# A change to a kernel

A Trainium2 kernel in raw Bass. Each change is traced through the code before it is run; then its result is given, and at the end why.

## The inputs

The reference program's inputs, by name, type and shape:

~~~text
L0_attn_x: float32 [8, 256, 128]
L0_attn_W_qkv: float32 [128, 384]
L0_attn_b_qkv: float32 [384]
L0_attn_A_qkv: float32 [128, 8]
L0_attn_B_qkv: float32 [8, 384]
L0_attn_W_proj: float32 [128, 128]
L0_attn_b_proj: float32 [128]
L0_attn_A_proj: float32 [128, 8]
L0_attn_B_proj: float32 [8, 128]
L0_ffn_weight_fp8: float32 [128, 128]
L0_ffn_bias: float32 [128]
L0_ffn_input_scale: float32 [1]
L0_ffn_weight_scale: float32 [1]
L1_attn_W_in: float32 [128, 512]
L1_attn_conv_w: float32 [256, 1, 4]
L1_attn_conv_b: float32 [256]
L1_attn_W_xproj: float32 [256, 33]
L1_attn_w_dt: float32 [256]
L1_attn_b_dt: float32 [256]
L1_attn_A_log: float32 [256, 16]
L1_attn_D_param: float32 [256]
L1_attn_W_out: float32 [256, 128]
L1_ffn_router_w: float32 [8, 128]
L1_ffn_w1: float32 [8, 128, 512]
L1_ffn_b1: float32 [8, 512]
L1_ffn_w2: float32 [8, 512, 128]
L1_ffn_b2: float32 [8, 128]
~~~

## The kernel

This version passes the check below. Parts that the changes do not touch are left out, as marked.

~~~python
from contextlib import ExitStack
import concourse.bass as bass
from concourse import mybir
F32 = mybir.dt.float32
BF16 = mybir.dt.bfloat16
I32 = mybir.dt.int32
U32 = mybir.dt.uint32
ALU = mybir.AluOpType
ACT = mybir.ActivationFunctionType
AX = mybir.AxisListType.X
P = 128
EPS = 1e-5
HEADS, HD = 16, 8
PAIRS = HEADS // 2
T = 512
TT = T // P
SEQ = 256
NB = T // SEQ
FP8_MAX = 448.0
STATES = 16
TAPS = 4
DB = 2
NC = 4
# ... lines 24 to 34 left out
SLOTS_A = 10
# ... lines 36 to 44 stand in the diff
        self.eng, self.sem, self.base, self.per, self.n = eng, sem, stage * per, per, 0
    def link(self, ins):
        self.n += 1
        ins.then_inc(self.sem, 1)
# ... lines 49 to 55 stand in the diff
    TILES = N // P
# ... lines 57 to 60 left out
    with ExitStack() as ctx:
        def sb(name, shape, dt=F32):
            return ctx.enter_context(nc.sbuf_tensor(name, shape, dt))
        def psum(name, shape=(P, 512), dt=F32):
            return ctx.enter_context(nc.psum_tensor(name, list(shape), dt))
        def sem(name):
            return ctx.enter_context(nc.semaphore(name))
        ident = sb("ident", [P, P])
# ... lines 69 to 71 left out
        wproj = sb("wproj", [P, P])
        aq = sb("aq", [8, P])
        bq = sb("bq", [8, 384])
# ... lines 75 to 85 stand in the diff
        rwT = sb("rwT", [P, EXPERTS])
# ... lines 87 to 92 left out
        mhalf = sb("mhalf", [P, TT])
# ... lines 94 to 96 left out
        def col(n):
            nonlocal NCOL
            a = cols[:, NCOL:NCOL + n]
# ... lines 100 to 106 stand in the diff
        bproj_row = rows[:, P:2 * P]
# ... lines 108 to 113 left out
        vaug = sb("vaug", [P, TT, HEADS, VW])
        mx = [sb(f"mx{n}", [P, 32], BF16) for n in range(2)]
# ... lines 116 to 121 stand in the diff
        otok = sb("otok", [P, TT, P])
# ... lines 123 to 138 stand in the diff
        bcf = sb("bcf", [2 * STATES, T])
        x2 = sb("x2", [P, TT, P])
        xc = sb("xc", [P, DB, T])
        sz = sb("sz", [P, DB, T])
        dlt = sb("dlt", [P, DB, T])
        dx = sb("dx", [P, DB, T])
        brep = [sb(f"brep{n}", [P, NC, T]) for n in range(2)]
        crep = [sb(f"crep{n}", [P, NC, T]) for n in range(2)]
        da = [sb(f"da{n}", [P, NC, T]) for n in range(2)]
# ... lines 148 to 153 stand in the diff
        lge = sb("lge", [P, TT, EXPERTS])
# ... lines 155 to 171 left out
        GF = psum("GF")
        Y = [psum("Y0"), psum("Y1")]
# ... lines 174 to 187 left out
        mrow_in = [sem("mrow_in0"), sem("mrow_in1")]
# ... lines 189 to 197 stand in the diff
        c_in = [sem("c_in0"), sem("c_in1")]
# ... lines 199 to 202 left out
        scanned = sem("scanned")
# ... lines 204 to 210 stand in the diff
        b1_in = sem("b1_in")
# ... lines 212 to 214 left out
        eo_out = [sem("eo_out0"), sem("eo_out1")]
# ... lines 216 to 226 stand in the diff
        def wait_apart(eng, signal, count):
            wait(eng, signal, count)
            eng.sem_inc(passed, 1)
        def is_first(g):
            return isinstance(g, int) and g == 0
# ... lines 232 to 264 left out
        def _(sp):
            def load(signal, *pairs):
                for dst, src in pairs:
                    sp.dma_start(dst, src).then_inc(signal, 16)
            load(wa_in, (wqkv[:], wqkv_in), (aq[:], aqkvT_in[:, 0:P]), (bq[:], aqkvT_in[:, P:]), (cols[:], cols_in),
# ... lines 270 to 276 stand in the diff
                for r in range(SLOTS // P):
                    sp.dma_start(buf[r * P:(r + 1) * P, :], zeros[:]).then_inc(zeroed, 16)
            def load_states(s_, c, which):
                dst, signal = (brep, crep)[which][c % 2], (b_in, c_in)[which][c % 2]
                row = which * STATES + NC * c
                if c >= 2 and which == 0:
                    wait_apart(sp, u_ready, 3 * (8 * s_ + 2 * (c - 1)))
                if c >= 2 and which == 1:
                    wait_apart(sp, h_ready, 2 * (8 * s_ + 2 * (c - 1)))
                sp.dma_start(dst[:], bcd[bass.ds(s_, 1), row:row + NC, :].rearrange("o n t -> o (n t)")
                                 .to_broadcast([P, NC * T]).rearrange("p (n t) -> p n t", n=NC)).then_inc(signal, 16)
# ... lines 288 to 326 left out
            def phase(part, a, f, s_, nxt=None):
# ... lines 328 to 333 left out
                for t, k, n in subslots(part, a, f, s_):
                    if n == 3 and a is not None and k < 8:
                        q = k
                        b, j = q // 4, 2 * (q % 4)
                        sp.wait_ge(mrow_ready, 8 * a + q + 1)
                        for i in range(2):
                            dst = qs[64 * i + STACK:64 * i + STACK + 1, b, j:j + 2, :]
# ... lines 341 to 345 left out
                if nxt is not None:
# ... lines 347 to 353 stand in the diff
            stages(sp, phase, between)
            sp.wait_ge(y_mm, 8 * GROUPS)
            for e in range(EXPERTS):
                w = e % 2
                if e >= 2:
                    sp.wait_ge(e_pe, turn_count(e - 2))
                    sp.dma_start(xe[w], buf[e * CAP:(e + 1) * CAP, :].rearrange("(t p) c -> p t c", p=P)
                                 ).then_inc(tok_in[w], 16)
                    sp.wait_ge(e_pe, down_count(e - 2))
                    sp.wait_ge(e_dve, e - 1)
                sp.dma_start(w1s[w], w1_in[e]).then_inc(we_in[w], 16)
                sp.dma_start(w2s[w], w2_in[e].rearrange("(f p) d -> p f d", p=P)).then_inc(we_in[w], 16)
                sp.dma_start(b2s[w], b2_in[e].partition_broadcast(P)).then_inc(we_in[w], 16)
                if e == 1:
                    sp.wait_ge(scattered, 16 * TILES)
                    for w in range(2):
# ... lines 370 to 376 stand in the diff
        @block.tensor
        def _(pe):
            pe.wait_ge(wa_in, 16 * LOADS_A)
            pe.matmul(E[0][:, 0:384], aq[:], bq[:], start=True, stop=True).then_inc(prep_pe, 1)
            pe.wait_ge(prep_dve, 2)
            def turn(dst, src, n=TT):
                for t in range(n):
                    last = pe.transpose(dst[:, t * P:(t + 1) * P], src[:, t, :], ident[:])
                return last
            def attend_qk(a):
                pe.wait_ge(xT_in, 16 * (a + 1))
                wait(pe, max_read, 32 * a - 1)
# ... lines 389 to 422 left out
            def value_head(a, q, n):
                b, h = q // 4, 4 * (q % 4) + n
                pe.wait_ge(exp_done, 32 * a + 4 * q + n + 1)
                if n == 0:
                    if q == 0:
                        pe.wait_ge(vaug_ready, a + 1)
                    wait(pe, ov_read, 8 * a + q)
# ... lines 430 to 433 left out
            def states_sum(g, st, n, count):
                c, db = st // DB, st % DB
                if count == NC and n % 2 == 0:
                    pe.wait_ge(h_ready, 2 * (8 * g + st) + n // 2 + 1)
# ... lines 438 to 515 stand in the diff
                        pe.matmul(counts[:, v + 1:], ones[:], oh[:, v:v + 1, :].to_broadcast([P, TT - 1 - v, EXPERTS]),
# ... lines 517 to 581 left out
        def _(act):
# ... lines 583 to 605 left out
            def read_values(a, q):
                act.wait_ge(pv_mm, 32 * a + 4 * q + 4)
                if q == 0:
                    wait(act, f_pe, FPE * (a - 1) + 4)
                b = q // 4
                act.copy(oq[:, q % 4, b * SEQ:(b + 1) * SEQ], V[:, 0:SEQ]).then_inc(ov_read, 1)
            def decay(g, st, n):
                c, db = st // DB, st % DB
                if st == 0 and n == 0:
                    act.wait_ge(committed, g + 1)
                if st >= 2 and n == 0:
                    act.wait_ge(scanned, 2 * (8 * g + st - 1))
                last = act.activation(da[st % 2][:, n, :], dlt[:, db, :], ACT.Exp,
# ... lines 619 to 664 stand in the diff
                for t, k, n in subslots(part, a, f, s_):
# ... lines 666 to 673 left out
                    if s_ is not None:
                        if k < 7:
                            decay(s_, k + 1, n)
                    if f is not None:
# ... lines 678 to 692 stand in the diff
            stages(act, phase, between)
            act.wait_ge(b1_in, 16)
            for e in range(EXPERTS):
                act.wait_ge(e_pe, turn_count(e))
                act.copy(xeT[e % 2], (GF, M[1])[e % 2][:, 0:CAP]).then_inc(e_act, 1)
                for f, bank in enumerate((E[0], E[1], M[0], V)):
                    act.wait_ge(e_pe, up_count(e, f))
# ... lines 700 to 705 stand in the diff
            dve.wait_ge(wa_in, 16 * LOADS_A)
            prep.link(dve.tensor_scalar(bqs[:], bqc, HD ** -0.5, None, ALU.mult))
# ... lines 708 to 711 left out
            def prepare_rest():
# ... lines 713 to 715 left out
                dve.wait_ge(w_in, 16 * LOADS)
# ... lines 717 to 721 left out
                prep.link(dve.tensor_scalar(wf[:], wf[:], scales[:, 0:1], scales[:, 1:2], ALU.mult, ALU.mult))
                prep.link(dve.reciprocal(rscale[:], scales[:, 0:1]))
# ... lines 724 to 749 stand in the diff
                    dve.tensor_tensor(qf[:], qf[:], qparts[:, :, 0, :], ALU.subtract).then_inc(q_split, 1)
# ... lines 751 to 755 left out
            def attend_v(a):
                dve.wait_ge(qkv_mm, 3 * a + 3)
                dve.tensor_tensor(vaug[:, :, :, 0:HD], V[:].rearrange("p (t h d) -> p t h d", t=TT, d=HD),
                                  bv_row.rearrange("p (h d) -> p h d", d=HD).unsqueeze(1)
                                  .to_broadcast([P, TT, HEADS, HD]), ALU.add).then_inc(vaug_ready, 1)
# ... lines 761 to 772 left out
            def scan_half(g, st, half):
# ... lines 774 to 777 left out
                dve.tensor_tensor_scan(ub, da[st % 2][:, at, :].rearrange("p n t -> p (n t)"), ub, 0.0,
                                       ALU.mult, ALU.add).then_inc(scanned, 1)
            def gate_half(g, st, half):
# ... lines 781 to 784 left out
                dve.tensor_tensor(u[st % 3][:, at, :], u[st % 3][:, at, :], crep[c % 2][:, at, :], ALU.mult
# ... lines 786 to 807 stand in the diff
                    ch.link(dve.tensor_scalar(qc, qc, -FP8_MAX, None, ALU.max))
                if t == 14:
                    ch.link(dve.tensor_scalar(qm.bitcast(I32), qc.bitcast(I32), 0x7F800000, None, ALU.bitwise_and))
                    ch.link(dve.tensor_scalar(qm, qm, 2.0 ** -6, 1.5 * 2.0 ** 20, ALU.max, ALU.mult))
# ... lines 812 to 845 stand in the diff
                ch.link(dve.scalar_tensor_tensor(dlt[:], pre[:], 0.0, cacc[:], ALU.max, ALU.add))
                dve.tensor_tensor(dx[:], dlt[:], xn[:], ALU.mult)
                dve.tensor_copy(xc[:], xn[:])
                dve.tensor_copy(sz[:], szn[:]).then_inc(committed, 1)
                ch.done()
            def phase(part, a, f, s_, nxt=None):
# ... lines 852 to 854 left out
                bg = back_of(s_) if part == 0 else None
                chb = Chain(dve, c_back, bg, CBACK) if bg is not None else None
                for t, k, n in subslots(part, a, f, s_):
# ... lines 858 to 863 left out
                    if a is not None and n == 3 and k < 8:
# ... lines 865 to 870 stand in the diff
                    chb.done()
                if ch is not None and part == 0:
                    assert ch.n == CSPLIT, ch.n
# ... lines 874 to 891 stand in the diff
                if a is not None:
# ... lines 893 to 899 left out
                    ch.done()
# ... lines 901 to 913 stand in the diff
                    dve.wait_ge(b_pe, BPE * g + 3)
                    ch.link(dve.tensor_copy(lg[:].rearrange("p t e -> p (t e)"), W[:, 0:TT * EXPERTS]))
# ... lines 916 to 927 stand in the diff
                    dve.wait_ge(b_pe, BPE * g + 4)
                    ch.link(dve.tensor_tensor(lge[:], W[:, 0:TT * EXPERTS].rearrange("p (t e) -> p t e", t=TT),
# ... lines 930 to 942 left out
                    dve.tensor_copy(sidx[:], pos).then_inc(b_dve, 1)
            stages(dve, phase, between)
            for e in range(EXPERTS):
# ... lines 946 to 950 left out
                dve.tensor_tensor(ye[w], Y[w][:, 0:CAP].rearrange("p (t c) -> p t c", c=P),
                                  b2s[w].unsqueeze(1).to_broadcast([P, ST, P]), ALU.add).then_inc(e_dve, 1)
# ... lines 953 to 967 stand in the diff
            pool.memset(zeros[:], 0.0).then_inc(consts, 1)
            pool.memset(ident[:], 0.0).then_inc(consts, 1)
            pool.memset(ones[:], 1.0).then_inc(consts, 1)
            pool.memset(mhalf[:], -0.5).then_inc(consts, 1)
# ... lines 972 to 975 left out
            pool.affine_select(out=ident[:], in_=ident[:], compare_op=ALU.not_equal, fill=1.0, base=0,
                               pattern=[[-1, P]], channel_multiplier=1).then_inc(consts, 1)
# ... lines 978 to 986 stand in the diff
# ... lines 987 to 989 left out
                    if st == 2:
                        wait(pool, b_pe, BPE * (g - 1) + 1)
                    if st >= 3:
                        pool.wait_ge(y_mm, 8 * g + st - 2)
                pool.tensor_tensor(u[st % 3][:, at, :], brep[c % 2][:, at, :],
                                   dx[:, db, :].unsqueeze(1).to_broadcast([P, 2, T]), ALU.mult).then_inc(u_ready, 1)
# ... lines 996 to 999 left out
            def fold(g, st):
                pool.wait_ge(h_ready, 2 * (8 * g + st + 1))
                ub = u[st % 3]
                pool.tensor_tensor(ub[:, 0:2, :], ub[:, 0:2, :], ub[:, 2:4, :], ALU.add).then_inc(a_ready, 1)
            def front(g, t):
                if t == 3:
# ... lines 1006 to 1019 stand in the diff
                for t in range(TT):
                    pool.indirect_dma_start(buf, bass.IndirectOffsetOnAxis(ap=sidx[:, t:t + 1], axis=0),
                                            x3[:, t, :], None).then_inc(scattered, 16)
            def phase(part, a, f, s_, nxt=None):
                bg = back_of(s_) if part == 0 else None
# ... lines 1025 to 1028 left out
                for t, k, n in subslots(part, a, f, s_):
# ... lines 1030 to 1036 stand in the diff
                        if n in (1, 2) and k < 7:
# ... lines 1038 to 1040 left out
                    if bg is not None and t == 9:
                        scatter(bg)
                    if bg is not None and t == SPLIT - 1:
# ... lines 1044 to 1050 stand in the diff
            for e in range(EXPERTS):
# ... lines 1052 to 1056 left out
            for g in range(GROUPS + 1):
                if g < GROUPS:
                    for t in range(g * TT, (g + 1) * TT):
                        pool.indirect_dma_start(yall[:, t, :], None, eo,
# ... lines 1061 to 1067 stand in the diff
    from concourse.bass_utils import run_bass_kernel_spmd as run
    a = {k: np.asarray(v) for k, v in inputs.items()}
    x = a["L0_attn_x"]
    B, S, C = x.shape
    flat = x.reshape(B * S, C)
    by_block = lambda v: v.reshape(DB, P, -1).transpose(1, 0, 2).reshape(P, -1)
    bq = a["L0_attn_b_qkv"]
    arrays = {
        "xT": flat.T, "x": flat,
# ... lines 1077 to 1084 stand in the diff
        "win": a["L1_attn_W_in"], "wx": a["L1_attn_W_xproj"], "wout": a["L1_attn_W_out"],
# ... lines 1086 to 1102 left out
~~~

## The check

Each version is built for the chip and then run in the instruction-level simulator with its race detector on. The run must end, and the outputs must be finite and agree with the reference within bounds. A version can fail by a data race, a semaphore race, a deadlock, NaN or inf, wrong values, a read of memory that it has not written, or a refusal by the build. The simulator fills memory that was never written with NaN and refuses most reads of bytes that still belong to an earlier tile. The race detector takes semaphore waits and drains, with what follows from them, as order. Queue order serves between TensorE's matmuls and transposes, except in the row-tile case below; on another engine it does not order a compute instruction's write after an earlier compute instruction's read, whatever the distance. It also counts as data races, when nothing orders them, two engines on one PSUM bank and 32-partition quadrant, reads included; two matmuls from different row tiles of one tiling mode into one bank and quadrant; and two Pool instructions in which different Q7 cores both read or both write the same 16 partitions, the cores being counted from each operand's start partition. A wait on an engine's compute instruction covers its earlier compute instructions. Most reads of SBUF or PSUM bytes last written under another tensor's name are refused, padding included.

## Change 1, to the kernel above

~~~diff
--- before.py
+++ after.py
@@ -36,9 +36,10 @@
 SLOTS_F = 10
 SPLIT = JOBS - 4
 SLOTS_S = 9
+TAIL = 35
 STEPS_B = 12
 CONSTS = 8
-CFRONT, CSPLIT, CCOMMIT, CBACK = 19, 17, 1, 20
+CFRONT, CSPLIT, CCOMMIT, CBACK = 13, 13, 1, 19
 STACK = len(QPARTS) * HD
 class Chain:
     def __init__(self, eng, sem, stage, per):
@@ -49,7 +50,7 @@
         self.eng.wait_ge(self.sem, self.base + self.n)
     def done(self):
         assert self.n == self.per, (self.n, self.per)
-def layers(nc, xT_in_d, x_in_d, wqkv_in, aqkvT_in, wproj_in, aprojT_in, rows_in, cols_in, wfp8T_in, scales_in,
+def layers(nc, xT_in_d, x_in_d, wqkv_in, aqkvT_in, wproj_in, aprojT_in, rows_in, conv_in, cols_in, wfp8T_in, scales_in,
            win_in, wx_in, wout_in, rwT_in, w1_in, b1c_in, w2_in, b2_in, buf, eo, parts, bcd, out):
     N = x_in_d.shape[0]
     GROUPS = N // T
@@ -75,11 +76,12 @@
         ap_ = sb("ap_", [8, P])
         bp = sb("bp", [8, P])
         rows = sb("rows", [P, 3 * P + 2 * P])
-        cols = sb("cols", [P, 2 + DB * (TAPS + 3 + STATES)])
+        cols = sb("cols", [P, 2 + DB * (3 + STATES)])
         wf = sb("wf", [P, P])
         scales = sb("scales", [P, 2])
         rscale = sb("rscale", [P, 1])
         win = sb("win", [P, 4 * P])
+        wconv = sb("wconv", [P, TAPS, DB * P])
         wx = sb("wx", [P, DB, 33])
         wd = sb("wd", [P, DB, DB * P])
         wout = sb("wout", [P, DB, P])
@@ -100,7 +102,6 @@
             NCOL += n
             return a
         bqc, bkc = col(1), col(1)
-        convw = col(DB * TAPS)
         convb, dpar, bdt = col(DB), col(DB), col(DB)
         alog = col(DB * STATES)
         bv_row = rows[:, 0:P]
@@ -116,6 +117,7 @@
         mrow = [sb(f"mrow{n}", [32, P], BF16) for n in range(2)]
         probs = sb("probs", [P, 4, 2, SEQ])
         qf = sb("qf", [P, 2, T])
+        conv_rows = probs[:, 0:2].rearrange("p a k t -> p (a k t)")
         oq = sb("oq", [P, 4, T])
         xtok = sb("xtok", [P, TT, P])
         rden = sb("rden", [P, TT, HEADS])
@@ -123,16 +125,14 @@
         oT = sb("oT", [P, T])
         x1 = sb("x1", [P, TT, P])
         x2n = sb("x2n", [P, TT, P])
-        res = sb("res", [P, TT, P])
-        st6 = sb("st6", [P, TT, 6])
-        mv = sb("mv", [P, TT, 2])
-        vpe = sb("vpe", [P, TT])
-        rstd = sb("rstd", [P, TT])
+        norms = [[sb(f"{what}{n}", [P, TT] + rest) for what, rest in
+                  (("st6", [6]), ("mv", [2]), ("vpe", []), ("negmean", []), ("rstd", []), ("shift", []))]
+                 for n in range(2)]
         pre = sb("pre", [P, DB, T])
         qc, qm = pre[:, 0, :], pre[:, 1, :]
         x2T = sb("x2T", [P, T])
         xq = x2T[:]
-        xpad = sb("xpad", [P, DB, NB, SEQ + TAPS - 1])
+        x2pad = sb("x2pad", [P, NB, SEQ + TAPS - 1])
         cacc = sb("cacc", [P, DB, T])
         xn = sb("xn", [P, DB, T])
         szn = sb("szn", [P, DB, T])
@@ -148,6 +148,7 @@
         u = [sb(f"u{n}", [P, NC, T]) for n in range(3)]
         yg = u[2][:, 0:DB, :]
         x3 = sb("x3", [P, TT, P])
+        res4 = [brep[1][:, n, :].rearrange("p (t c) -> p t c", c=P) for n in range(2)]
         x3T = x2T
         x3all = sb("x3all", [P, TILES, P])
         lg = sb("lg", [P, TT, EXPERTS])
@@ -189,9 +190,10 @@
         qk_mm, exp_done, pv_mm = sem("qk_mm"), sem("exp_done"), sem("pv_mm")
         ov_read = sem("ov_read")
         f_pe, f_act, f_dve, f_pool = sem("f_pe"), sem("f_act"), sem("f_dve"), sem("f_pool")
-        FPE, FACT, FDVE, FPOOL = 16, 12, 9, 2
+        FPE, FACT, FDVE, FPOOL = 16, 14, 6, 2
         varf_ready, rstdf_ready = sem("varf_ready"), sem("rstdf_ready")
         varb_ready, rstdb_ready = sem("varb_ready"), sem("rstdb_ready")
+        powf, powb = sem("powf"), sem("powb")
         committed = sem("committed")
         bc_out = sem("bc_out")
         b_in = [sem("b_in0"), sem("b_in1")]
@@ -204,7 +206,7 @@
         y_mm = sem("y_mm")
         y_in = sem("y_in")
         b_pe, b_act, b_dve = sem("b_pe"), sem("b_act"), sem("b_dve")
-        BPE, BACT, BDVE = 4, 3, 5
+        BPE, BACT, BDVE = 4, 4, 4
         scattered = sem("scattered")
         c_att, c_front, c_back = sem("c_att"), sem("c_front"), sem("c_back")
         c_commit = sem("c_commit")
@@ -216,11 +218,11 @@
         e_pe, e_act, e_dve = sem("e_pe"), sem("e_act"), sem("e_dve")
         EPE, EACT = 2 + FB, 1 + FB
         gathered = [sem(f"gathered{g}") for g in range(GROUPS)]
-        z_dve = sem("z_dve")
+        z_act = sem("z_act")
         out_done = sem("out_done")
         block = ctx.enter_context(nc.Block())
-        LOADS_A, LOADS = 5, 9
-        PREP_DVE = 17
+        LOADS_A, LOADS = 5, 10
+        PREP_DVE = 18
         def wait(eng, signal, count):
             if not isinstance(count, int) or count > 0:
                 eng.wait_ge(signal, count)
@@ -270,7 +272,7 @@
                  (rows[:], rows_in.partition_broadcast(P)))
             def load_rest():
                 load(w_in, (wproj[:], wproj_in), (ap_[:], aprojT_in[:, 0:P]), (bp[:], aprojT_in[:, P:]),
-                     (wf[:], wfp8T_in), (scales[:], scales_in.partition_broadcast(P)), (win[:], win_in),
+                     (wf[:], wfp8T_in), (scales[:], scales_in.partition_broadcast(P)), (win[:], win_in), (conv_rows, conv_in.partition_broadcast(P)),
                      (wx[:], wx_in.rearrange("(b p) n -> p b n", p=P)),
                      (wout[:], wout_in.rearrange("(b p) n -> p b n", p=P)), (rwT[:], rwT_in))
                 sp.wait_ge(consts, CONSTS)
@@ -347,7 +349,7 @@
                     store_part(nxt, 0)
                     store_part(nxt, 1)
                 if f is not None and part == 1:
-                    sp.wait_ge(f_act, FACT * f + 8)
+                    sp.wait_ge(f_act, FACT * f + 10)
                     sp.dma_start(bcd[bass.ds(f, 1), :, :].rearrange("o n t -> (o n) t"), bcf[:]).then_inc(bc_out, 16)
                 if nxt is not None:
                     store_part(nxt, 2)
@@ -370,7 +372,7 @@
                         sp.dma_start(xe[w], buf[w * CAP:(w + 1) * CAP, :].rearrange("(t p) c -> p t c", p=P)
                                      ).then_inc(tok_in[w], 16)
             for g in range(GROUPS):
-                sp.wait_ge(z_dve, g + 1)
+                sp.wait_ge(z_act, g + 1)
                 sp.dma_start(out[g * T:(g + 1) * T, :].rearrange("(t p) c -> p t c", p=P),
                              x3all[:, g * TT:(g + 1) * TT, :]).then_inc(out_done, 16)
             sp.wait_ge(out_done, 16 * GROUPS)
@@ -438,78 +440,86 @@
                 if count < NC and n == 0:
                     pe.wait_ge(a_ready, 8 * g + st + 1)
                     if st == 1:
-                        wait(pe, b_dve, BDVE * (g - 1) + 5)
+                        wait(pe, b_dve, BDVE * (g - 1) + 4)
                 last = pe.matmul(Y[db][:], ident[:], u[st % 3][:, n, :], start=(c == 0 and n == 0),
                                  stop=(c == CHUNKS - 1 and n == count - 1), skip_group_check=True)
                 if n == count - 1:
                     last.then_inc(y_mm, 1)
             def front(g, t):
                 F, A, D = FPE * g, FACT * g, FDVE * g
-                if t in (0, 1, 2, 3):
-                    tt = t
+                if t < 4:
                     if t == 0:
                         wait(pe, ov_read, 8 * (g + 1))
                         wait(pe, f_act, A)
                     else:
-                        pe.wait_ge(f_dve, D + tt)
-                    turn(GF, oq[:, :, tt * P:(tt + 1) * P]).then_inc(f_pe, 1)
-                if t == 4:
+                        pe.wait_ge(f_dve, D + t)
+                    turn(GF, oq[:, :, t * P:(t + 1) * P]).then_inc(f_pe, 1)
+                if t == 5:
                     pe.wait_ge(f_dve, D + 4)
                     turn(GF, otok).then_inc(f_pe, 1)
-                if t == 6:
+                if t == 7:
                     pe.wait_ge(f_act, A + 1)
-                    for m in range(TT):
-                        last = pe.matmul(GF[:, m * P:(m + 1) * P], oT[:, m * P:(m + 1) * P], wproj[:],
-                                         start=True, stop=True)
+                    pe.wait_ge(f_pool, FPOOL * g + 1)
+                    product_and_rest(GF, oT, wproj, xtok).then_inc(f_pe, 1)
+                if t == 12:
+                    pe.wait_ge(f_act, A + 2)
+                    turn(GF, x1).then_inc(f_pe, 1)
+                if t == 17:
+                    pe.wait_ge(f_dve, D + 5)
+                    pe.wait_ge(f_pool, FPOOL * g + 2)
+                    product_and_rest(GF, xq, wf, xtok).then_inc(f_pe, 1)
+                if t == 22:
+                    pe.wait_ge(f_act, A + 3)
+                    turn(GF, x2n).then_inc(f_pe, 1)
+                if t in (23, 24):
+                    db = t - 23
+                    pe.wait_ge(f_act, A + 4 + db)
+                    for k in range(TAPS):
+                        last = pe.matmul(GF[:].rearrange("p (b t) -> p b t", b=NB), wconv[:, k, db * P:(db + 1) * P],
+                                         x2pad[:, :, k:k + SEQ], start=(k == 0), stop=(k == TAPS - 1))
                     last.then_inc(f_pe, 1)
-                if t == 12:
-                    pe.wait_ge(f_dve, D + 5)
-                    turn(GF, x1).then_inc(f_pe, 1)
-                if t == 16:
-                    pe.wait_ge(f_dve, D + 6)
-                    for m in range(TT):
-                        last = pe.matmul(GF[:, m * P:(m + 1) * P], xq[:, m * P:(m + 1) * P], wf[:],
-                                         start=True, stop=True)
-                    last.then_inc(f_pe, 1)
-                if t == 22:
-                    pe.wait_ge(f_dve, D + 7)
-                    turn(GF, x2n).then_inc(f_pe, 1)
-                if t in (24, 26, 28, 30):
-                    n = (t - 24) // 2
-                    pe.wait_ge(f_act, A + 2 + n)
-                    pe.matmul(GF[:], win[:, n * P:(n + 1) * P], x2T[:], start=True, stop=True
-                              ).then_inc(f_pe, 1)
-                if t == 33:
-                    pe.wait_ge(f_act, A + 7)
+                if t in (25, 26):
+                    db = t - 25
+                    pe.wait_ge(f_act, A + 6 + db)
+                    pe.matmul(GF[:].rearrange("p (b t) -> p b t", b=NB), win[:, (DB + db) * P:(DB + db + 1) * P],
+                              x2pad[:, :, TAPS - 1:], start=True, stop=True).then_inc(f_pe, 1)
+                if t == 28:
+                    pe.wait_ge(f_act, A + 9)
                     for eb in range(DB):
                         last = pe.matmul(GF[0:32, :], wx[:, eb, 1:33], xn[:, eb, :], start=(eb == 0), stop=(eb == 1))
                     last.then_inc(f_pe, 1)
-                if t in (35, 37):
-                    db = (t - 35) // 2
-                    pe.wait_ge(f_act, A + 8 + db)
+                if t in (29, 30):
+                    db = t - 29
+                    pe.wait_ge(f_act, A + 10 + db)
                     for eb in range(DB):
                         last = pe.matmul(GF[:], wd[:, eb, db * P:(db + 1) * P], xn[:, eb, :],
                                          start=(eb == 0), stop=(eb == 1))
                     last.then_inc(f_pe, 1)
+            def product_and_rest(dst, xT_, w, rest):
+                for m in range(TT):
+                    pe.matmul(dst[:, m * P:(m + 1) * P], xT_[:, m * P:(m + 1) * P], w[:], start=True, stop=False)
+                    last = pe.matmul(dst[:, m * P:(m + 1) * P], ident[:], rest[:, m, :], start=False, stop=True)
+                return last
             def back(g, t, W):
                 if t == 0:
                     pe.wait_ge(b_dve, BDVE * g + 1)
                     for m in range(TT):
                         for db in range(DB):
-                            last = pe.matmul(W[:, m * P:(m + 1) * P], yg[:, db, m * P:(m + 1) * P], wout[:, db, :],
-                                             start=(db == 0), stop=(db == 1))
+                            pe.matmul(W[:, m * P:(m + 1) * P], yg[:, db, m * P:(m + 1) * P], wout[:, db, :],
+                                      start=(db == 0), stop=False)
+                        last = pe.matmul(W[:, m * P:(m + 1) * P], ident[:], x2[:, m, :], start=False, stop=True)
                     last.then_inc(b_pe, 1)
                 if t == 4:
-                    pe.wait_ge(b_dve, BDVE * g + 2)
+                    pe.wait_ge(b_act, BACT * g + 1)
                     turn(W, x3).then_inc(b_pe, 1)
                 if t == 5:
-                    pe.wait_ge(b_act, BACT * g + 1)
+                    pe.wait_ge(b_act, BACT * g + 2)
                     for m in range(TT):
                         last = pe.matmul(W[:, m * 8:(m + 1) * 8], x3T[:, m * P:(m + 1) * P], rwT[:],
                                          start=True, stop=True)
                     last.then_inc(b_pe, 1)
                 if t == 8:
-                    pe.wait_ge(b_dve, BDVE * g + 4)
+                    pe.wait_ge(b_dve, BDVE * g + 3)
                     counts = W[:, 0:TT * EXPERTS].rearrange("p (t e) -> p t e", t=TT)
                     pe.matmul(counts, tri[:], oh[:], start=True, stop=False, skip_group_check=True)
                     for v in range(TT - 1):
@@ -619,46 +629,59 @@
                                       scale=aneg[:, db, NC * c + n:NC * c + n + 1])
                 if n == NC - 1:
                     last.then_inc(da_ready, 1)
+            def norm_apply(norm, signal, count, src, dst):
+                act.wait_ge(signal, count)
+                rstd, shift = norm[4], norm[5]
+                for t in range(TT):
+                    last = act.activation(dst[:, t, :], src[:, t, :], ACT.Identity, bias=shift[:, t:t + 1],
+                                          scale=rstd[:, t:t + 1])
+                return last
+            def tiles(bank):
+                return bank[:].rearrange("p (t c) -> p t c", c=P)
             def front(g, t):
                 F = FPE * g
                 if t == 5:
                     act.wait_ge(f_pe, F + 5)
                     act.copy(oT[:], GF[:]).then_inc(f_act, 1)
-                if t == 23:
+                if t == 11:
+                    norm_apply(norms[0], rstdf_ready, 2 * g + 1, tiles(GF), x1).then_inc(f_act, 1)
+                if t == 21:
+                    norm_apply(norms[0], rstdf_ready, 2 * g + 2, tiles(GF), x2n).then_inc(f_act, 1)
+                if t == 22:
                     act.wait_ge(f_pe, F + 9)
-                    act.copy(x2T[:], GF[:]).then_inc(f_act, 1)
-                if t in (25, 27):
-                    db = (t - 25) // 2
+                    act.copy(x2pad[:, :, TAPS - 1:], GF[:].rearrange("p (b t) -> p b t", b=NB)).then_inc(f_act, 1)
+                if t in (23, 24):
+                    db = t - 23
                     act.wait_ge(f_pe, F + 10 + db)
-                    act.copy(xpad[:, db, :, TAPS - 1:], GF[:].rearrange("p (b t) -> p b t", b=NB)
-                             ).then_inc(f_act, 1)
-                if t in (29, 31):
-                    db = (t - 29) // 2
+                    act.activation(cacc[:, db, :], GF[:], ACT.Identity, bias=convb[:, db:db + 1]).then_inc(f_act, 1)
+                if t in (25, 26):
+                    db = t - 25
                     act.wait_ge(f_pe, F + 12 + db)
                     act.copy(szn[:, db, :], GF[:]).then_inc(f_act, 1)
-                if t == 32:
-                    act.wait_ge(f_act, FACT * g + 6)
+                if t == 27:
+                    act.wait_ge(f_act, FACT * g + 8)
                     act.activation(szn[:], szn[:], ACT.Silu)
-                    act.wait_ge(f_dve, FDVE * g + 8)
                     act.activation(xn[:], cacc[:], ACT.Silu).then_inc(f_act, 1)
-                if t == 34:
+                if t == 28:
                     act.wait_ge(f_pe, F + 14)
                     act.copy(bcf[:], GF[0:32, :]).then_inc(f_act, 1)
-                if t in (36, 38):
-                    db = (t - 36) // 2
+                if t in (29, 30):
+                    db = t - 29
                     act.wait_ge(f_pe, F + 15 + db)
                     act.activation(pre[:, db, :], GF[:], ACT.Identity, bias=bdt[:, db:db + 1]).then_inc(f_act, 1)
-                if t == 39:
-                    act.wait_ge(f_dve, FDVE * g + 9)
+                if t == 32:
+                    act.wait_ge(f_dve, FDVE * g + 6)
                     act.activation(cacc[:], cacc[:], ACT.Exp).then_inc(f_act, 1)
-                    act.wait_ge(f_act, FACT * g + 11)
+                    act.wait_ge(f_act, FACT * g + 13)
                     act.activation(cacc[:], cacc[:], ACT.Ln, bias=1.0).then_inc(f_act, 1)
             def back(g, t, W):
+                if t == 3:
+                    norm_apply(norms[1], rstdb_ready, g + 1, tiles(W), x3).then_inc(b_act, 1)
                 if t == 4:
                     act.wait_ge(b_pe, BPE * g + 2)
                     act.copy(x3T[:], W[:]).then_inc(b_act, 1)
                 if t == 6:
-                    act.wait_ge(b_dve, BDVE * g + 3)
+                    act.wait_ge(b_dve, BDVE * g + 2)
                     act.activation(lge[:], lg[:], ACT.Exp).then_inc(b_act, 1)
                     act.copy(x3all[:, bass.ds(g * TT, TT), :], x3[:]).then_inc(b_act, 1)
             def phase(part, a, f, s_, nxt=None):
@@ -678,15 +701,14 @@
                         front(f, t)
                     if back_of(s_) is not None:
                         back(back_of(s_), t, Y[1] if a is not None else M[1])
+                    if f is not None and TAIL <= t < TAIL + NC:
+                        decay(f, 0, t - TAIL)
                     if nxt is not None and JOBS <= t < JOBS + 3:
                         attend_pre(nxt, t - JOBS)
             def between(a, g, f):
                 if is_first(a):
                     for step in range(3):
                         attend_pre(a, step)
-                if f is not None:
-                    for n in range(NC):
-                        decay(f, 0, n)
                 if g is not None and f is None:
                     for t in range(STEPS_B):
                         back(g, t, M[1])
@@ -700,6 +722,9 @@
                     if e >= 1 and f == 0:
                         act.wait_ge(e_pe, down_count(e - 1))
                     act.activation(hT[f], bank[:, 0:CAP], ACT.Gelu, bias=b1c[:, e, f:f + 1]).then_inc(e_act, 1)
+            for g in range(GROUPS):
+                norm_apply(norms[1], rstdb_ready, GROUPS + g + 1, res4[g % 2], x3all[:, g * TT:(g + 1) * TT, :]
+                           ).then_inc(z_act, 1)
         @block.vector
         def _(dve):
             prep = Chain(dve, prep_dve, 0, PREP_DVE)
@@ -724,26 +749,26 @@
                 prep.link(dve.tensor_copy(key8[:], key8i[:]))
                 prep.link(dve.tensor_copy(dump[:], dumpi[:]))
                 prep.link(dve.memset(carry[:], 0.0))
-                prep.link(dve.memset(xpad[:], 0.0))
+                prep.link(dve.memset(x2pad[:], 0.0))
+                prep.link(dve.tensor_tensor(wconv[:], conv_rows.rearrange("p (k c) -> p k c", k=TAPS),
+                                            win[:, 0:DB * P].unsqueeze(1).to_broadcast([P, TAPS, DB * P]), ALU.mult))
                 dve.wait_ge(prep_pe, 2)
                 prep.link(dve.scalar_tensor_tensor(wproj[:], GF[:, 0:P], 2.0, wproj[:], ALU.mult, ALU.add))
                 prep.done()
-            def norm_stats(ch, ready):
+            def norm_stats(norm, src, ch, ready):
+                st6, mv, vpe, negmean = norm[:4]
                 for t in range(TT):
-                    last = dve.bn_stats(st6[:, t, :], res[:, t, :])
+                    last = dve.bn_stats(st6[:, t, :], src[:, t, :])
                 ch.n += 1
                 last.then_inc(ch.sem, 1)
                 wait_apart(dve, ch.sem, ch.base + ch.n)
                 for t in range(TT):
                     last = dve.bn_aggr(mv[:, t, :], st6[:, t, :])
                 ch.link(last)
+                dve.tensor_scalar(negmean[:], mv[:, :, 0], -1.0, None, ALU.mult)
                 dve.tensor_scalar(vpe[:], mv[:, :, 1], EPS, None, ALU.add).then_inc(ready, 1)
-            def norm_apply(signal, count, dst):
-                dve.wait_ge(signal, count)
-                for t in range(TT):
-                    last = dve.tensor_scalar(dst[:, t, :], res[:, t, :], mv[:, t, 0:1], rstd[:, t:t + 1],
-                                             ALU.subtract, ALU.mult)
-                return last
+            def tiles(bank):
+                return bank[:].rearrange("p (t c) -> p t c", c=P)
             def attend_split(a, step):
                 if step == 0:
                     dve.wait_ge(q_read, 4 * a + 3)
@@ -786,22 +811,16 @@
                                   ).then_inc(h_ready, 1)
             def front(g, t, ch):
                 F, A, D = FPE * g, FACT * g, FDVE * g
-                flat = lambda a: a.rearrange("p t c -> p (t c)")
-                if t in (0, 1, 2, 3):
-                    tt = t
-                    dve.wait_ge(f_pe, F + tt + 1)
+                if t < 4:
+                    dve.wait_ge(f_pe, F + t + 1)
                     v = GF[:].rearrange("p (h w) -> p h w", w=VW)
-                    ch.link(dve.reciprocal(rden[:, tt, :], v[:, :, HD]))
-                    dve.tensor_tensor(otok[:, tt, :].rearrange("p (h d) -> p h d", d=HD), v[:, :, 0:HD],
-                                      rden[:, tt, :].unsqueeze(2).to_broadcast([P, HEADS, HD]), ALU.mult
+                    ch.link(dve.reciprocal(rden[:, t, :], v[:, :, HD]))
+                    dve.tensor_tensor(otok[:, t, :].rearrange("p (h d) -> p h d", d=HD), v[:, :, 0:HD],
+                                      rden[:, t, :].unsqueeze(2).to_broadcast([P, HEADS, HD]), ALU.mult
                                       ).then_inc(f_dve, 1)
-                if t == 7:
+                if t == 8:
                     dve.wait_ge(f_pe, F + 6)
-                    dve.wait_ge(f_pool, FPOOL * g + 1)
-                    ch.link(dve.tensor_tensor(flat(res[:]), GF[:], flat(xtok[:]), ALU.add))
-                    norm_stats(ch, varf_ready)
-                if t == 11:
-                    norm_apply(rstdf_ready, 2 * g + 1, x1).then_inc(f_dve, 1)
+                    norm_stats(norms[0], tiles(GF), ch, varf_ready)
                 if t == 13:
                     dve.wait_ge(f_pe, F + 7)
                     ch.link(dve.tensor_scalar(qc, GF[:], rscale[:, 0:1], FP8_MAX, ALU.mult, ALU.min))
@@ -812,34 +831,20 @@
                 if t == 15:
                     ch.link(dve.tensor_tensor(qc, qc, qm, ALU.add))
                     dve.tensor_tensor(xq, qc, qm, ALU.subtract).then_inc(f_dve, 1)
-                if t == 17:
+                if t == 18:
                     dve.wait_ge(f_pe, F + 8)
-                    dve.wait_ge(f_pool, FPOOL * g + 2)
-                    ch.link(dve.tensor_tensor(flat(res[:]), GF[:], flat(xtok[:]), ALU.add))
-                    norm_stats(ch, varf_ready)
-                if t == 21:
-                    norm_apply(rstdf_ready, 2 * g + 2, x2n).then_inc(f_dve, 1)
-                if t in (26, 27, 28, 29, 30):
-                    for db in range(DB):
-                        k = t - 26 - db
-                        if not 0 <= k < TAPS:
-                            continue
-                        if k == 0:
-                            dve.wait_ge(f_act, A + 3 + db)
-                        src = xpad[:, db, :, k:k + SEQ]
-                        dst = cacc[:, db, :].rearrange("p (b t) -> p b t", b=NB)
-                        w = convw[:, db * TAPS + k:db * TAPS + k + 1]
-                        if k == 0:
-                            last = dve.tensor_scalar(dst, src, w, convb[:, db:db + 1], ALU.mult, ALU.add)
-                        else:
-                            last = dve.scalar_tensor_tensor(dst, src, w, dst, ALU.mult, ALU.add)
-                    if t < 30:
-                        ch.link(last)
-                    else:
-                        last.then_inc(f_dve, 1)
-                if t == 38:
-                    dve.wait_ge(f_act, A + 10)
+                    norm_stats(norms[0], tiles(GF), ch, varf_ready)
+                if t == 31:
+                    dve.wait_ge(f_act, A + 12)
                     dve.scalar_tensor_tensor(cacc[:], pre[:], -1.0, pre[:], ALU.mult, ALU.min).then_inc(f_dve, 1)
+            def y_out(g):
+                dve.wait_ge(y_mm, 8 * (g + 1))
+                for db in range(DB):
+                    last = dve.scalar_tensor_tensor(yg[:, db, :], xc[:, db, :], dpar[:, db:db + 1], Y[db][:],
+                                                    ALU.mult, ALU.add)
+                last.then_inc(y_in, 1)
+                dve.wait_ge(y_in, g + 1)
+                dve.tensor_tensor(yg, yg, sz[:], ALU.mult).then_inc(b_dve, 1)
             def commit(f):
                 ch = Chain(dve, c_commit, f, CCOMMIT)
                 dve.wait_ge(f_act, FACT * (f + 1))
@@ -865,6 +870,12 @@
                         max_rows(a, k)
                     if bg is not None:
                         back(bg, t, Y[1] if a is not None else M[1], chb, s_)
+                    if s_ is not None and t == TAIL - 1:
+                        y_out(s_)
+                    if f is not None and t == TAIL:
+                        commit(f)
+                        if is_first(f):
+                            dve.tensor_copy(x2[:], x2n[:])
                     if nxt is not None and t - JOBS in (1, 3):
                         attend_split(nxt, (t - JOBS) // 2)
                 if chb is not None:
@@ -874,18 +885,6 @@
                 if ch is not None and part == 1:
                     ch.done()
             def between(a, g, f):
-                if g is not None:
-                    dve.wait_ge(y_mm, 8 * (g + 1))
-                    for db in range(DB):
-                        last = dve.scalar_tensor_tensor(yg[:, db, :], xc[:, db, :], dpar[:, db:db + 1], Y[db][:],
-                                                        ALU.mult, ALU.add)
-                    last.then_inc(y_in, 1)
-                    dve.wait_ge(y_in, g + 1)
-                    dve.tensor_tensor(yg, yg, sz[:], ALU.mult).then_inc(b_dve, 1)
-                if f is not None:
-                    commit(f)
-                    if g is None:
-                        dve.tensor_copy(x2[:], x2n[:])
                 if is_first(a):
                     attend_split(a, 0)
                     attend_split(a, 1)
@@ -901,13 +900,9 @@
             def back(g, t, W, ch, f):
                 if t == 1:
                     dve.wait_ge(b_pe, BPE * g + 1)
-                    ch.link(dve.tensor_tensor(res[:].rearrange("p t c -> p (t c)"), W[:],
-                                              x2[:].rearrange("p t c -> p (t c)"), ALU.add))
-                    norm_stats(ch, varb_ready)
+                    norm_stats(norms[1], tiles(W), ch, varb_ready)
                     if f is not None:
                         dve.tensor_copy(x2[:], x2n[:])
-                if t == 3:
-                    norm_apply(rstdb_ready, g + 1, x3).then_inc(b_dve, 1)
                 top, total, prob, kmax, pos, first, kept, slot = (r4[:, n, :] for n in range(8))
                 wide = lambda a: a.unsqueeze(2).to_broadcast([P, TT, EXPERTS])
                 if t == 5:
@@ -916,12 +911,12 @@
                     ch.link(dve.tensor_reduce(top, lg[:], AX, ALU.max))
                     dve.tensor_tensor(lg[:], lg[:], wide(top), ALU.subtract).then_inc(b_dve, 1)
                 if t == 7:
-                    dve.wait_ge(b_dve, BDVE * g + 3)
+                    dve.wait_ge(b_dve, BDVE * g + 2)
                     ch.link(dve.scalar_tensor_tensor(oh[:], lg[:], 0.0, key8[:], ALU.is_ge, ALU.mult))
                     ch.link(dve.tensor_reduce(kmax, oh[:], AX, ALU.max))
                     dve.tensor_tensor(oh[:], key8[:], wide(kmax), ALU.is_equal).then_inc(b_dve, 1)
                 if t == 8:
-                    dve.wait_ge(b_act, BACT * g + 2)
+                    dve.wait_ge(b_act, BACT * g + 3)
                     ch.link(dve.tensor_reduce(total, lge[:], AX, ALU.add))
                     ch.link(dve.reciprocal(prob, total))
                     dve.tensor_scalar(first, kmax, -float(CAP), float(CAP * EXPERTS), ALU.mult, ALU.add)
@@ -953,15 +948,17 @@
             for g in range(GROUPS):
                 ch = Chain(dve, c_back, 0, CBACK * GROUPS + 4 * (g + 1))
                 ch.n = CBACK * GROUPS + 4 * g
+                res = res4[g % 2]
+                if g >= 2:
+                    dve.wait_ge(z_act, g - 1)
                 mine = x3all[:, g * TT:(g + 1) * TT, :]
                 got = yall[:, g * TT:(g + 1) * TT, :]
                 dve.wait_ge(gathered[g], 16 * TT)
                 dve.wait_ge(b_act, BACT * GROUPS)
                 ch.link(dve.tensor_tensor(got, got, gate[:, g * TT:(g + 1) * TT].unsqueeze(2)
                                           .to_broadcast([P, TT, P]), ALU.mult))
-                ch.link(dve.tensor_tensor(res[:], got, mine, ALU.add))
-                norm_stats(ch, varb_ready)
-                norm_apply(rstdb_ready, GROUPS + g + 1, mine).then_inc(z_dve, 1)
+                ch.link(dve.tensor_tensor(res, got, mine, ALU.add))
+                norm_stats(norms[1], res, ch, varb_ready)
                 ch.done()
         @block.gpsimd
         def _(pool):
@@ -978,9 +975,12 @@
             pool.affine_select(out=tri[:], in_=ones[:], compare_op=ALU.is_ge, fill=0.0, base=0,
                                pattern=[[1, P]], channel_multiplier=-1).then_inc(consts, 1)
             assert CONSTS == 8
-            def power(ready, signal, count):
+            def power(norm, ready, own, signal, count):
+                vpe, negmean, rstd, shift = norm[2:]
                 pool.wait_ge(ready, count)
-                pool.tensor_tensor(rstd[:], vpe[:], mhalf[:], ALU.pow).then_inc(signal, 1)
+                pool.tensor_tensor(rstd[:], vpe[:], mhalf[:], ALU.pow).then_inc(own, 1)
+                pool.wait_ge(own, count)
+                pool.tensor_tensor(shift[:], negmean[:], rstd[:], ALU.mult).then_inc(signal, 1)
             def increments(g, st, half):
                 c, db, at = st // DB, st % DB, slice(2 * half, 2 * half + 2)
                 if half == 0:
@@ -1006,14 +1006,14 @@
                     pool.wait_ge(x_in, 16 * (g + 1))
                     pool.tensor_tensor(xtok[:], xtok[:], bproj_row.unsqueeze(1).to_broadcast([P, TT, P]), ALU.add
                                        ).then_inc(f_pool, 1)
-                if t == 8:
-                    power(varf_ready, rstdf_ready, 2 * g + 1)
+                if t == 9:
+                    power(norms[0], varf_ready, powf, rstdf_ready, 2 * g + 1)
                 if t == 13:
-                    pool.wait_ge(f_dve, FDVE * g + 5)
+                    pool.wait_ge(f_act, FACT * g + 2)
                     pool.tensor_tensor(xtok[:], x1[:], bff_row.unsqueeze(1).to_broadcast([P, TT, P]), ALU.add
                                        ).then_inc(f_pool, 1)
-                if t == 18:
-                    power(varf_ready, rstdf_ready, 2 * g + 2)
+                if t == 19:
+                    power(norms[0], varf_ready, powf, rstdf_ready, 2 * g + 2)
             def scatter(g):
                 wait_apart(pool, b_dve, BDVE * (g + 1))
                 pool.wait_ge(zeroed, 16 * (SLOTS // P))
@@ -1030,7 +1030,7 @@
                     if f is not None:
                         front(f, t)
                     if bg is not None and t == 2:
-                        power(varb_ready, rstdb_ready, bg + 1)
+                        power(norms[1], varb_ready, powb, rstdb_ready, bg + 1)
                     if s_ is not None:
                         if n == 0 and 1 <= k <= 8 and a is not None:
                             fold(s_, k - 1)
@@ -1044,7 +1044,7 @@
                         pool.wait_ge(scattered, 16 * TT * (bg + 1))
             def between(a, g, f):
                 if g is not None and f is None:
-                    power(varb_ready, rstdb_ready, g + 1)
+                    power(norms[1], varb_ready, powb, rstdb_ready, g + 1)
                     scatter(g)
             pool.wait_ge(w_in, 16 * LOADS)
             stages(pool, phase, between)
@@ -1061,7 +1061,7 @@
                                                 bass.IndirectOffsetOnAxis(ap=gidx[:, t:t + 1], axis=0)
                                                 ).then_inc(gathered[g], 16)
                 if g >= 1:
-                    power(varb_ready, rstdb_ready, GROUPS + g)
+                    power(norms[1], varb_ready, powb, rstdb_ready, GROUPS + g)
 def kernel(**inputs):
     import numpy as np
     import concourse.bacc as bacc
@@ -1077,8 +1077,9 @@
         "wqkv": a["L0_attn_W_qkv"], "abqkv": np.concatenate([a["L0_attn_A_qkv"].T, a["L0_attn_B_qkv"]], 1),
         "wproj": a["L0_attn_W_proj"], "abproj": np.concatenate([a["L0_attn_A_proj"].T, a["L0_attn_B_proj"]], 1),
         "rows": np.concatenate([bq[2 * C:], a["L0_attn_b_proj"], a["L0_ffn_bias"], a["L1_attn_w_dt"]]),
-        "cols": np.concatenate([bq[0:C, None], bq[C:2 * C, None], by_block(a["L1_attn_conv_w"]),
-                                by_block(a["L1_attn_conv_b"]), by_block(a["L1_attn_D_param"]),
+        "conv": a["L1_attn_conv_w"].reshape(-1, TAPS).T.reshape(-1),
+        "cols": np.concatenate([bq[0:C, None], bq[C:2 * C, None], by_block(a["L1_attn_conv_b"]),
+                                by_block(a["L1_attn_D_param"]),
                                 by_block(a["L1_attn_b_dt"]), by_block(a["L1_attn_A_log"])], 1),
         "wfp8T": a["L0_ffn_weight_fp8"].T,
         "scales": np.concatenate([a["L0_ffn_input_scale"], a["L0_ffn_weight_scale"]]),
~~~

### Trace

**Step 1, inventory in diff order.**
- Constants: TAIL=35, CFRONT/CSPLIT 13/13, CBACK 19.
- Arguments: `conv_in` joins. SBUF: `cols` shrinks; `wconv` is new; `conv_rows` is a view of `probs`; `res` and the single `st6/mv/vpe/rstd` go; two `norms` sets and `x2pad` come (for `xpad`); `res4` is two views of `brep[1]`.
- Semaphores: FACT 14, FDVE 6, BACT 4, BDVE 4; new `powf`, `powb`; `z_dve` becomes `z_act`; LOADS 10, PREP_DVE 18.
- SP: one more load, waits renumbered.
- PE: front renumbered, residuals added by identity matmuls, convolution by four matmuls per block; back adds `x2`.
- ACT: normalisation applied here, decay moved to t 35..38, a final loop over GROUPS.
- DVE: `norm_apply` removed, `y_out` at t 34, `commit` at t 35, final loop uses `res4`.
- Pool: `power` takes two instructions. Host: "conv" array.

**Step 2, counts.** Front `f_pe`: 4 (t 0..3), then t 5, 7, 12, 17, 22 give 9, t 23..26 give 13, t 28 gives 14, t 29, 30 give 16. `f_act`: t 5, 11, 21, 22 give 4, t 23..26 give 8, then 9, 10, 11, 12, and two at t 32 give 14. `f_dve`: 4, t 15, t 31 give 6. Links: 4+2+2+2+1+2 = 13, all by t 18. In the old code 17 links fell in part 0, which puts its end after t 27, so SPLIT is 28 and JOBS 32. CBACK loses the one residual add. `b_act`: t 3, t 4, two at t 6. `b_dve`: `y_out`, t 5, t 7, `sidx`. All agree with the constants.

**Step 3, `wconv`.** Does the load fill what is read? `probs[:, 0:2]` holds 2·2·256 = 1024 values, as does TAPS·DB·P. Ten pairs stand in `load_rest`. The host gives tap-major rows, so `wconv[p,k,c] = w[c,k]·win[p,c]`, and the matmul over `x2pad[:, :, k:k + SEQ]` is the same convolution. The view keeps the name `probs`. Could the first exponential overwrite it early? The call site of `prepare_rest` is left out. If it precedes the phases, the row maxima that DVE makes later stand between. This is open but looks closed by that order.

**Step 4, `x2pad` and GF.** The pads come from DVE's prep memset; ACT fills columns 3.. after `f_pe` F+9, itself behind DVE work. PE t 12 rewrites GF only after `f_act, A + 2`, which follows `rstdf_ready`, hence DVE's `bn_stats` reads too. PE t 23 waits A+4, t 24 waits A+5, t 25 waits A+6, t 26 waits A+7, t 28 waits A+9: each is the evacuation of the preceding contents. Only TensorE writes this bank there, and every group starts with `start=True`. For the interleaved `product_and_rest`, each pair of matmuls closes its own columns before the next start clears the bank's bits, so no open sum is lost.

**Step 5, `xtok`, `x2`, `x2n`.** Pool overwrites `xtok` at t 13 after A+2, which is past PE's read at t 7. SP's reload wait for `xtok` is left out. DVE overwrites `x2` at back t 1 behind `b_pe` BPE·g+1, past PE's new identity read. ACT's `x2n` write at t 21 follows `rstdf_ready`, which Pool raises after `varf_ready` from DVE t 18, later than the DVE copy.

**Step 6, moving `y_out` and `commit`.** Can DVE at t 34 wait for a sum that needs later DVE work? `y_mm` 8(s+1) needs the sum of st 7. Pool's `fold(s_, k - 1)` at k=8, n=0 already needs both gates of st 7, so they lie at or before the start of that slot as far as printed lines show. The exact DVE lines are left out. ACT reaches Ln at t 32 needing `f_dve` D+6 from DVE t 31. ACT's decay at t 35 needs `committed`, made at DVE t 35 out of earlier things. No cycle is visible. `commit` writes `xc` and `sz` after `y_in` and the link's wait, both covering the earlier reads on that queue. A phase with only states has 9·4 = 36 subslots, so t 34 exists.

**Step 7, norms inside the phases.** `norms[0]` is reused at t 18: DVE waits `f_pe` F+8, which lies behind `f_act` A+2 and so behind the Pool's power and ACT's read of `shift`. `norms[1]` from one back to the next is ordered through `b_act` and `b_pe`.

**Step 8, norms in the final loop.** The removed line was `norm_apply(rstdb_ready, GROUPS + g + 1, mine)` on DVE. It made DVE wait for Pool's power of group g before group g+1. What replaces that wait? Only `if g >= 2: dve.wait_ge(z_act, g - 1)`.
- DVE g=0: waits `gathered[0]` and `b_act`, writes `res4[0]`, then `norms[1]`'s `st6`, `mv`, `negmean`, `vpe`; `varb_ready` becomes GROUPS+1.
- DVE g=1: waits `gathered[1]` and `b_act, BACT * GROUPS` (long met), then Chain links on its own semaphore, then writes `negmean` and `vpe` again in the same set.
- Pool g=1: issues the gathers of group 1 first, then `power(norms[1], ..., GROUPS + 1)`, which reads `vpe` and `negmean` of group 0.

So `gathered[1]` comes from DMAs issued before the power of group 0 and says nothing about it. No chain leads from Pool's `pool.tensor_tensor(rstd[:], vpe[:], ...)` or the `shift` product to DVE's write of `vpe` or `negmean` at g=1. The Trainium skill's overview says that engines run in parallel and need a semaphore between them.

**Step 9, does g ≥ 2 close it?** At g=2, `z_act` ≥ 1 covers group 0's application only. The power of group 1, which reads the same `vpe`, stays unordered against DVE's g=2 write. The wait protects the two `res4` slots, while the statistics have one slot.

**Step 10, the same set on ACT.** ACT's loop reads `rstd` and `shift` of `norms[1]` after `rstdb_ready` GROUPS+g+1. Pool's next power rewrites them after `varb_ready` GROUPS+g+2 and `powb`, neither of which follows ACT. That is a second unordered pair. The `varb_ready` increments all come from DVE in order, so no semaphore race is seen.

**Step 11, legality and space.** ACT and DVE reading PSUM, Pool working only on SBUF, and [P,1] scales are all legal. `wconv` adds 4096 bytes; `xpad` to `x2pad` and `res` return about 4120. Growth is small.

**Step 12, forecast.** The loop indices over several groups (g ≥ 2 is written for) make the missing order present on every schedule: one statistics set `norms[1]` serves consecutive groups with no wait of DVE on Pool, or of Pool on ACT. Wrong values could follow on the chip, but a detector of unordered accesses should report first. A deadlock in the moved phase work or the left-out lines is the lesser risk. A data race on `vpe`/`negmean`, or `rstd`/`shift`, in the final loop is expected.

Verdict before the run: it fails with a data race (chance of passing: 5 in 100).

### Result

The version failed with a data race.

~~~text
RaceCondition: Single-core race (core 0)
WRITE(negmean1) without proper synchronization with prior op READ(negmean1) which is Pool instruction #191, but this WRITE is only synchronized with Pool instructions through #169.
Prior Instruction I-5344 :  PL TensorTensor wait:S[powb]>=5 out=[dt.float32@shift1_set:[[4, 128], [1, 4]]] in=[dt.float32@negmean1_set:[[4, 128], [1, 4]], dt.float32@rstd1_set:[[4, 128], [1, 4]]] op=AluOpType.mult  update:S[rstdb_ready]++1
Current Instruction I-4858 : DVE TensorScalarPtr wait:S[c_back]>=84 out=[dt.float32@negmean1_set:[[4, 128], [1, 4]]] in=[dt.float32@mv1_set:[[8, 128], [2, 4]], -1] op0=AluOpType.mult reverse0=False op1=AluOpType.bypass reverse1=False apply_transpose=False is_tensor_scalar_addr=False is_scalar_tensor_tensor=False is_tensor_tensor_scan=False negate_second_output=False 
~~~

## Trying a fix

Step 8 found this fault. Pool's product waiting `powb` 5 reads `negmean1` for final group 0, while DVE's write behind `c_back` 84, which is 19·4+8, belongs to group 1. Steps 9 and 10 name the companions. Alternating `norms` like `res4` lets the `z_act` wait cover both.

~~~diff
--- before.py
+++ after.py
@@ -724,5 +724,5 @@
                     act.activation(hT[f], bank[:, 0:CAP], ACT.Gelu, bias=b1c[:, e, f:f + 1]).then_inc(e_act, 1)
             for g in range(GROUPS):
-                norm_apply(norms[1], rstdb_ready, GROUPS + g + 1, res4[g % 2], x3all[:, g * TT:(g + 1) * TT, :]
+                norm_apply(norms[g % 2], rstdb_ready, GROUPS + g + 1, res4[g % 2], x3all[:, g * TT:(g + 1) * TT, :]
                            ).then_inc(z_act, 1)
         @block.vector
@@ -959,5 +959,5 @@
                                           .to_broadcast([P, TT, P]), ALU.mult))
                 ch.link(dve.tensor_tensor(res, got, mine, ALU.add))
-                norm_stats(norms[1], res, ch, varb_ready)
+                norm_stats(norms[g % 2], res, ch, varb_ready)
                 ch.done()
         @block.gpsimd
@@ -1062,5 +1062,5 @@
                                                 ).then_inc(gathered[g], 16)
                 if g >= 1:
-                    power(norms[1], varb_ready, powb, rstdb_ready, GROUPS + g)
+                    power(norms[(g - 1) % 2], varb_ready, powb, rstdb_ready, GROUPS + g)
 def kernel(**inputs):
     import numpy as np
~~~

From group 2 on, `z_act` at g - 1 proves that ACT applied group g - 2, and hence that Pool finished its power, before DVE reuses that set. Pool's rewrite of `rstd` and `shift` follows DVE's `varb_ready`. Groups 0 and 1 take sets whose phase readers precede the `b_act` wait. Counts and space are unchanged. The remaining risk is a later fault in the final loop that this race hid. Chance of passing: 88 in 100.

The patched version passed the check.

The run confirms that two statistics sets with the kept `z_act` wait close the reported race; the patched version was not run on a chip. The patch cures the fault: it adds no wait and gives up neither an overlap nor a part of the change. The three hunks ran together, so none is proven alone, and the companion pair of step 10 was never reported by itself. No further printed place needs mending.

## Why change 1 failed

The deciding rule, that engines run in parallel and only semaphores order them, comes from the Trainium skill's architecture overview. In the passing kernel DVE's own `norm_apply(rstdb_ready, GROUPS + g + 1, mine)` waited for Pool's power before the next group's statistics, and the change took that wait away. A chip is exposed too: Pool could use group 1's mean for group 0. That was not run.

The trace in hindsight. The forecast was right, and step 8 decided it. Step 9 is sound. Step 10's second pair, Pool rewriting `rstd`/`shift` while ACT reads them, is also real in the printed code but was not reported; the patched version lacks it, because from group 2 on DVE's wait on `z_act` precedes the reuse of each set.

Step 6 is false in reach: "Pool's `fold(s_, k - 1)` at k=8, n=0 already needs both gates" holds only with `a is not None`; a states-only phase calls no fold. Step 4 is loose at t 28: A+9 is the Silu of `cacc` into `xn`, while the evacuation of the preceding contents is A+8, which A+9 covers. Step 3 rested on the left-out call of `prepare_rest` and step 6 on left-out DVE lines. The patched version, with those lines unchanged, settles both doubts under this check.

To carry over. When a consumer moves from one engine to another, list the waits that leave with it, and check that each small scratch buffer shared by loop iterations has as many slots as the remaining waits allow iterations in flight, or add a wait that orders its reuse; a wait for two data slots does not protect a single statistics slot.
